# A change to a kernel

A Trainium2 kernel in raw Bass. Each change is traced through the code before it is run; then its result is given, and at the end why.

## The inputs

From the reference program:

~~~python
kernel_name = 'mk_seq_preln_d2_jaxref_r4_5b9f25'
~~~

The reference program's inputs, by name, type and shape:

~~~text
L0_attn_x: float32 [2, 2048, 256]
L0_attn_norm_w: float32 [256]
L0_attn_norm_b: float32 [256]
L0_attn_W_in: float32 [256, 1024]
L0_attn_conv_w: float32 [512, 1, 4]
L0_attn_conv_b: float32 [512]
L0_attn_W_x: float32 [512, 96]
L0_attn_W_dt: float32 [64, 512]
L0_attn_b_dt: float32 [512]
L0_attn_A_log: float32 [512, 16]
L0_attn_D: float32 [512]
L0_attn_W_out: float32 [512, 256]
L0_ffn_sim_matrix: float32 [256, 16]
L0_ffn_gates: float32 [16]
L0_ffn_q_proj: float32 [16, 256, 64]
L0_ffn_k_proj: float32 [16, 256, 64]
L0_ffn_v_proj: float32 [16, 256, 64]
L0_ffn_o_proj: float32 [16, 64, 256]
L1_attn_Wq: float32 [256, 256]
L1_attn_bq: float32 [256]
L1_attn_Wk: float32 [64, 256]
L1_attn_bk: float32 [64]
L1_attn_Wv: float32 [64, 256]
L1_attn_bv: float32 [64]
L1_attn_Wo: float32 [256, 256]
L1_attn_bo: float32 [256]
L1_ffn_q_proj_w: float32 [128, 256]
L1_ffn_router_w: float32 [48, 128]
L1_ffn_aux_keys: float32 [1024, 128]
L1_ffn_aux_values: float32 [1024, 256]
L1_ffn_reliability_mask: float32 [1024]
L1_ffn_unc_w1: float32 [64, 256]
L1_ffn_unc_b1: float32 [64]
L1_ffn_unc_w2: float32 [1, 64]
L1_ffn_unc_b2: float32 [1]
L1_ffn_gate_w1: float32 []
L1_ffn_gate_bias: float32 []
~~~

## The kernel

This version passes the check below. Parts that the changes do not touch are left out, as marked.

~~~python
import numpy as np
import concourse.bass as bass
from concourse import mybir
from contextlib import ExitStack
FP32 = mybir.dt.float32
BF16 = mybir.dt.bfloat16
ALU = mybir.AluOpType
ACT = mybir.ActivationFunctionType
AXIS_X = mybir.AxisListType.X
ds = bass.ds
B, L, D = 2, 2048, 256
T = B * L
TILE = 128
NT = T // TILE
CH = 512
TPC = CH // TILE
NCH = T // CH
CPB = L // CH
KD = D // 128
DI, DTR, NS, KC = 512, 64, 16, 4
NDI = DI // 128
EPS = 1e-5
class Chain:
    def __init__(self, eng, sem, base=0):
        self.eng, self.sem, self.base, self.n = eng, sem, base, 0
    def mark(self, ins):
        ins.then_inc(self.sem, 1)
        self.n += 1
    def wait(self):
        self.eng.wait_ge(self.sem, self.base + self.n)
    def step(self, ins):
        self.mark(ins)
        self.wait()
# ... lines 34 to 37 left out
    def sb(self, name, shape, dt=FP32):
        return self.enter_context(self.nc.sbuf_tensor(f"{self.name}_{name}", shape, dt))
    def ps(self, name, shape, dt=FP32):
        return self.enter_context(self.nc.psum_tensor(f"{self.name}_{name}", shape, dt))
    def sem(self, name):
        self.sems.append(self.nc.alloc_semaphore(f"{self.name}_{name}"))
        return self.sems[-1]
# ... lines 45 to 48 left out
def chunk_layernorm(nc, ch, xin, xout, st, pow_in, pow_out, var_ready, rstd_ready, nth):
    for j in range(TPC):
        ch.mark(nc.vector.bn_stats(st[:, j, 0:6], xin[:, j, :]))
    ch.wait()
    me, mo, ve, vo = (st[:, :, k] for k in (1, 4, 2, 5))
    mean, diff = st[:, :, 6], st[:, :, 7]
    ch.mark(nc.vector.tensor_tensor(mean, me, mo, ALU.add))
    ch.mark(nc.vector.tensor_tensor(diff, me, mo, ALU.subtract))
    ch.step(nc.vector.tensor_tensor(pow_in[:, 0:TPC], ve, vo, ALU.add))
    ch.mark(nc.vector.tensor_scalar(mean, mean, 0.5, None, ALU.mult))
    ch.mark(nc.vector.tensor_tensor(diff, diff, diff, ALU.mult))
    ch.step(nc.vector.tensor_scalar(pow_in[:, 0:TPC], pow_in[:, 0:TPC], 1.0 / D, EPS, ALU.mult, ALU.add))
    nc.vector.scalar_tensor_tensor(pow_in[:, 0:TPC], diff, 0.25, pow_in[:, 0:TPC], ALU.mult, ALU.add).then_inc(var_ready, 1)
    ch.eng.wait_ge(rstd_ready, nth)
    for j in range(TPC):
        ch.mark(nc.vector.tensor_scalar(xout[:, j, :], xin[:, j, :], st[:, j, 6:7], pow_out[:, j:j + 1], ALU.subtract, ALU.mult))
CHUNK_LN_MARKS = TPC + 6 + TPC
def at_least(eng, sem, value):
    if not isinstance(value, int) or value > 0:
        eng.wait_ge(sem, value)
def mamba_front(nc, a):
    with Scope(nc, "front") as s:
        x, xr, xn = (s.sb(n, [128, 2, TPC, D]) for n in ("x", "xr", "xn"))
        st = s.sb("st", [128, 2, TPC, 6])
        mean, var, rstd, both, shift, grow = (s.sb(n, [128, 2, TPC]) for n in ("mean", "var", "rstd", "both", "shift", "grow"))
        sq, diff, mhalf = (s.sb(n, [128, TPC]) for n in ("sq", "diff", "mhalf"))
        ident = s.sb("ident", [128, 128])
        w_in = s.sb("w_in", [128, KD, 2 * DI])
# ... lines 77 to 86 left out
        pT = s.ps("pT", [128, KD, CH])
# ... lines 88 to 90 left out
        w_loaded, in_loaded, xr_out, u_out, g_out, d_out, bc_out = (s.sem(n) for n in (
            "w_loaded", "in_loaded", "xr_out", "u_out", "g_out", "d_out", "bc_out"))
# ... lines 93 to 96 left out
        dbl_psum, dbl_ready, dt_psum, dt_relu, dt_read, exp_ready, log_ready, d_ready = (s.sem(n) for n in (
            "dbl_psum", "dbl_ready", "dt_psum", "dt_relu", "dt_read", "exp_ready", "log_ready", "d_ready"))
        x_view = a["x"].rearrange("(n p) d -> p n d", p=128)
        xr_view = a["xr"].rearrange("(n p) d -> p n d", p=128)
        uT_view, gT_view, dT_view = (a[n].rearrange("(m p) t -> p m t", p=128) for n in ("uT", "gT", "dT"))
        WLOADS = 7
        with nc.Block() as block:
# ... lines 104 to 199 left out
                def statistics(c):
                    dve.wait_ge(x_in[c % 2], (c // 2 + 1) * 16)
                    at_least(dve, scale_ready, c - 1)
                    for j in range(TPC):
                        nc.vector.bn_stats(st[:, c % 2, j, :], x[:, c % 2, j, :]).then_inc(stats_ready, 1)
                def normalize(c):
                    dve.wait_ge(scale_ready, c + 1)
                    at_least(dve, xnT_psum, c - 1)
                    for j in range(TPC):
                        ins = nc.vector.tensor_scalar(xn[:, c % 2, j, :], x[:, c % 2, j, :], mean[:, c % 2, j:j + 1], both[:, c % 2, j:j + 1], ALU.subtract, ALU.mult)
                    ins.then_inc(xn_ready, 1)
# ... lines 211 to 255 left out
                def move_in(c):
                    act.wait_ge(xnT_psum, c + 1)
                    at_least(act, z_psum, (c - 1) * NDI)
                    for k in range(KD):
                        nc.scalar.activation(xnT[:, c % 2, k, :], pT[:, k, :], ACT.Identity, bias=norm_b[:, k:k + 1], scale=norm_w[:, k:k + 1]).then_inc(xnT_ready, 1)
# ... lines 261 to 316 left out
            def _(pe):
# ... lines 318 to 345 left out
                for c in range(NCH):
# ... lines 347 to 350 left out
                    for m in range(NDI):
                        pe.wait_ge(u_ready, c * NDI + m + 1)
                        ins = nc.tensor.matmul(pDBL[0:DTR + 2 * NS, :], w_x[:, m, :], uT[:, m, :], start=(m == 0), stop=(m == NDI - 1))
# ... lines 354 to 364 left out
def selective_scan(nc, a):
# ... lines 366 to 369 left out
    BQ = NS // 4
# ... lines 371 to 374 left out
    with Scope(nc, "scan") as s:
        ident = s.sb("ident", [128, 128])
# ... lines 377 to 389 left out
        unit_in, g_in, y_out = ([s.sem(f"{n}_{par}") for par in ("even", "odd")] for n in ("unit_in", "g_in", "y_out"))
        b_in = [[s.sem(f"b_in_{par}{i}") for i in range(4)] for par in ("even", "odd")]
# ... lines 392 to 394 left out
        dT_view, uT_view, gT_view, yT_view = (a[n].rearrange("(m p) t -> p m t", p=128) for n in ("dT", "uT", "gT", "yT"))
        BC = a["BC"]
        with nc.Block() as block:
            @block.sync
            def _(sp):
# ... lines 400 to 406 left out
                def load_b(u, i):
                    src = BC[i * BQ:(i + 1) * BQ, u * CH:(u + 1) * CH]
# ... lines 409 to 438 left out
            def _(pool):
# ... lines 440 to 444 left out
                for u in range(UNITS):
                    for n in range(NS):
                        pool.wait_ge(du_ready, u + 1)
                        pool.wait_ge(b_in[u % 2][n // BQ], (u // 2 + 1) * 16)
                        G = u * NS + n
# ... lines 450 to 455 left out
            def _(act):
# ... lines 457 to 467 left out
                for k in range(LAST * NDI):
# ... lines 469 to 474 left out
                    if k == 1:
# ... lines 476 to 478 left out
                        nc.scalar.activation(c_t[:].rearrange("p t n -> p (t n)"), hT[:, 1, :], ACT.Copy).then_inc(c_ready, 1)
# ... lines 480 to 485 left out
            def _(dve):
# ... lines 487 to 491 left out
                def keep_state(G):
                    dve.wait_ge(scan_done, (G + 1) * NDI)
                    nc.vector.reduce_max(states[:, G % NS, :], h[:, G % NH, :, CH - 1:CH], AXIS_X).then_inc(state_kept, 1)
# ... lines 495 to 512 left out
            def _(pe):
# ... lines 514 to 520 left out
                def add(i):
# ... lines 522 to 526 left out
                    for m in range(NDI):
                        last = nc.tensor.matmul(y_acc[:, m, tile * 128:(tile + 1) * 128], hcT[:, i % NHC, m * 128:(m + 1) * 128], ident[:],
# ... lines 529 to 536 left out
                for t in range(NT):
                    last = nc.tensor.transpose(hT[:, 1, t * NS:(t + 1) * NS], c_rows[:, t * 128:(t + 1) * 128], ident[0:NS, 0:NS])
                last.then_inc(c_psum, 1)
                added = 0
                for i in range(LAST * TPC):
                    G, tile = divmod(i, TPC)
                    u, n = divmod(G, G_UNIT)
# ... lines 544 to 546 left out
                    ready = u * I_UNIT if u and i % I_UNIT < HOLD else i - 1
                    for _ in range(2):
                        if added < ready:
                            add(added)
                            added += 1
                    if tile == TPC - 1 and n in D_AT:
                        skip(u, D_AT.index(n))
                for i in range(added, LAST * TPC):
                    add(i)
        s.clear()
NE, HD = 16, 64
QKV = 3 * HD
def expert_front(nc, a):
    with Scope(nc, "moe") as s:
        w_out = s.sb("w_out", [128, NDI, D])
        w_qkv = s.sb("w_qkv", [128, KD, NE * QKV])
        sim, sim_sq = s.sb("sim", [128, KD, NE]), s.sb("sim_sq", [128, KD, NE])
        sim_inv, sim_eps = s.sb("sim_inv", [128, NE]), s.sb("sim_eps", [128, NE])
        gate_sig = s.sb("gate_sig", [128, NE])
        expert_no = s.sb("expert_no", [128, NE])
        ident, ones, mhalf = s.sb("ident", [128, 128]), s.sb("ones", [128, 128]), s.sb("mhalf", [128, NE])
        yT, xr = s.sb("yT", [128, NDI, CH]), s.sb("xr", [128, TPC, D])
# ... lines 569 to 681 stand in the diff
                    ch.mark(nc.vector.tensor_scalar(gated[:], logit[:], 0.0, None, ALU.max))
# ... lines 683 to 695 stand in the diff
                        ch.mark(nc.vector.tensor_scalar(fall[:, j, :], expert_no[:], top_f[:, j, 0:1], idle[:, j:j + 1], ALU.is_equal, ALU.mult))
                    for j in range(TPC):
                        ch.mark(nc.vector.tensor_scalar(fall2[:, j, :], expert_no[:], top_f[:, j, 1:2], idle[:, j:j + 1], ALU.is_equal, ALU.mult))
                    ch.wait()
                    ch.step(nc.vector.tensor_tensor(active[:], active[:], fall[:], ALU.add))
                    ch.step(nc.vector.tensor_tensor(active[:], active[:], fall2[:], ALU.add))
                    dve.wait_ge(exp_ready, c + 1)
# ... lines 703 to 804 stand in the diff
                    last.then_inc(xT_psum, 1)
                def logits(c):
                    pe.wait_ge(xT_ready, (c + 1) * KD)
# ... lines 808 to 861 stand in the diff
    GRP = CH // TILE
    SCALE = float(HD) ** -0.5
    KO = NE * HD // 128
    with Scope(nc, "causal") as s:
        ident, above = s.sb("ident", [128, 128]), s.sb("above", [128, 128])
        w_o = s.sb("w_o", [128, KO, D])
        qT, kT = s.sb("qT", [HD, L]), s.sb("kT", [HD, L])
        v, rw, x = s.sb("v", [128, QT, HD]), s.sb("rw", [128, QT, NE]), s.sb("x", [128, QT, D])
        probs = s.sb("probs", [128, 2, L])
        probsT = s.sb("probsT", [128, 2, CH])
        smax, nmax, ssum, rsum = (s.sb(n, [128, QT]) for n in ("smax", "nmax", "ssum", "rsum"))
        attn, mixed = s.sb("attn", [128, 2, HD]), s.sb("mixed", [128, 2, NE, HD])
        mixedT = s.sb("mixedT", [128, KO, TILE])
        pS = s.ps("pS", [128, L])
        pT = s.ps("pT", [128, 2, CH])
        pA, pO = s.ps("pA", [128, CH]), s.ps("pO", [128, CH])
        w_in, qk_in, v_in, rw_in, x_in, x_out = (s.sem(n) for n in ("w_in", "qk_in", "v_in", "rw_in", "x_in", "x_out"))
        (s_psum, masked, max_ready, nmax_ready, exp_done, mT_psum, mT_moved, pT_psum, pT_moved, attn_psum, rsum_ready, attn_ready,
         mix_ready, o_psum, x_ready) = (s.sem(n) for n in (
             "s_psum", "masked", "max_ready", "nmax_ready", "exp_done", "mT_psum", "mT_moved", "pT_psum", "pT_moved", "attn_psum", "rsum_ready",
             "attn_ready", "mix_ready", "o_psum", "x_ready"))
        rw_view, v_view, x1_view, x2_view = (a[n].rearrange("(n p) d -> p n d", p=128) for n in ("rw", "v0", "x1", "x2"))
# ... lines 884 to 893 left out
        assert len(uses) % 2 == 0
        def bank(kind, n):
            return uses.index((kind, n)) % 2
        with nc.Block() as block:
            @block.sync
            def _(sp):
                def load_qk(b):
                    sp.dma_start(qT[:], a["qkT"][0:HD, ds(b * L, L)]).then_inc(qk_in, 16)
                    sp.dma_start(kT[:], a["qkT"][HD:2 * HD, ds(b * L, L)]).then_inc(qk_in, 16)
                def load_v(b):
                    sp.dma_start(v[:], v_view[:, ds(b * QT, QT), :]).then_inc(v_in, 16)
                def load_rw(b):
                    sp.dma_start(rw[:], rw_view[:, ds(b * QT, QT), :]).then_inc(rw_in, 16)
                def load_x(b):
                    sp.dma_start(x[:], x1_view[:, ds(b * QT, QT), :]).then_inc(x_in, 16)
                def store_x(b):
                    n = QT // QUARTERS
                    for i in range(QUARTERS):
                        sp.wait_ge(x_ready, b * QT + (i + 1) * n)
                        sp.dma_start(x2_view[:, ds(b * QT + i * n, n), :], x[:, i * n:(i + 1) * n, :]).then_inc(x_out, 16)
                load_qk(0)
                sp.dma_start(above[:], a["above"]).then_inc(w_in, 16)
                sp.dma_start(ident[:], a["ident"]).then_inc(w_in, 16)
                load_v(0)
                load_rw(0)
                sp.dma_start(w_o[:], a["w_o"].rearrange("(m p) n -> p m n", p=128)).then_inc(w_in, 16)
                load_x(0)
                with sp.Fori(0, B - 1) as b:
# ... lines 922 to 925 left out
                    sp.wait_ge(mix_ready, (b + 1) * QT)
# ... lines 927 to 933 left out
            def _(dve):
                with dve.Fori(0, B) as b:
                    def peak(qt):
# ... lines 937 to 940 left out
                        nc.vector.reduce_max(smax[:, qt:qt + 1], pS[:, 0:(qt + 1) * 128], AXIS_X).then_inc(max_ready, 1)
# ... lines 942 to 979 left out
            def _(act):
# ... lines 981 to 998 left out
            def _(pe):
                with pe.Fori(0, B) as b:
# ... lines 1001 to 1007 left out
                    def bank_free(kind, n):
                        at = uses.index((kind, n)) - 2
                        if at < 0:
                            pe.wait_ge(mT_moved, b * 2 * QT)
                        elif uses[at][0] == "m":
                            pe.wait_ge(mT_moved, b * 2 * QT + uses[at][1] + 1)
                        else:
                            pe.wait_ge(pT_moved, b * PER_B + uses[at][1] + 1)
                    def mixed_transposes(t):
                        pe.wait_ge(mix_ready, b * QT + t + 1)
                        src = mixed[:, t % 2, :, :].rearrange("p e d -> p (e d)")
# ... lines 1019 to 1024 left out
                    def outputs(t, m0, m1):
                        for m in range(m0, m1):
# ... lines 1027 to 1030 left out
                            ins = nc.tensor.matmul(pO[:, 0:D], mixedT[:, m, :], w_o[:, m, :], start=(m == 0), stop=(m == KO - 1))
# ... lines 1032 to 1071 left out
NH, NKV, HW = 16, 4, 16
KVD = NKV * HW
def rotary_front(nc, a):
    with Scope(nc, "rot") as s:
# ... lines 1076 to 1078 left out
        ident, mhalf = s.sb("ident", [128, 128]), s.sb("mhalf", [128, TPC])
# ... lines 1080 to 1083 left out
        x, xh = s.sb("x", [128, 2, TPC, D]), s.sb("xh", [128, TPC, D])
        st, var, rstd = s.sb("st", [128, TPC, 8]), s.sb("var", [128, TPC]), s.sb("rstd", [128, TPC])
        xT = s.sb("xT", [128, 2, KD, CH])
# ... lines 1087 to 1089 left out
        pP = s.ps("pP", [128, 4, CH])
        pT = s.ps("pT", [128, KD, CH])
        pV = s.ps("pV", [128, CH])
        w_in = s.sem("w_in")
# ... lines 1094 to 1096 left out
             "dve_sem", "half_set", "var_ready", "rstd_ready", "xh_ready", "xT_psum", "xT_ready", "p_psum", "straight_ready",
             "crossed_ready", "q_ready", "part0", "part1", "rest_ready", "part2", "v_psum", "v_ready", "parts_out", "v_out"))
        x_view, v_view = (a[n].rearrange("(n p) d -> p n d", p=128) for n in ("x2", "v1"))
        W = D + KVD
        NW = 9
# ... lines 1102 to 1135 left out
                def root(c):
                    pool.wait_ge(var_ready, c + 1)
                    nc.gpsimd.tensor_tensor(rstd[:], var[:], mhalf[:], ALU.pow).then_inc(rstd_ready, 1)
# ... lines 1139 to 1185 left out
                def move_in(c, par):
                    act.wait_ge(xT_psum, c + 1)
                    at_least(act, v_psum, c - 1)
                    for k in range(KD):
                        nc.scalar.activation(xT[:, par, k, :], pT[:, k, :], ACT.Copy).then_inc(xT_ready, 1)
# ... lines 1191 to 1234 left out
def full_attention(nc, a):
    G = NH // NKV
# ... lines 1237 to 1273 left out
        ident, ident_bf = s.sb("ident", [128, 128]), s.sb("ident_bf", [128, 128], BF16)
# ... lines 1275 to 1292 left out
        kmax_in, kexp_in, v_in = ([s.sem(f"{n}_{par}") for par in ("even", "odd")] for n in ("kmax_in", "kexp_in", "v_in"))
# ... lines 1294 to 1296 left out
        peak_ready, parts_ready, split_sem, inv_ready, ctx_ready = (s.sem(n) for n in ("peak_ready", "parts_ready", "split_sem", "inv_ready", "ctx_ready"))
        v_view = a["v1"].rearrange("(n p) d -> p n d", p=128)
# ... lines 1299 to 1466 left out
                def bank_free(item, u, start, end):
                    p = UNIT.index(item) - EB
                    prior, v = (UNIT[p], u) if p >= 0 else (UNIT[p + P_UNIT], u - 1)
                    if (start and p < 0) or gone(prior, start and p >= 0, end and p >= 0):
                        return
                    if prior[0] == "e":
                        at_least(pe, exp_done, v * E_UNIT + prior[1] + 1)
                    elif prior[0] == "row":
                        at_least(pe, row_moved, of_unit(prior, v) * G + prior[1] + 1)
                    else:
                        at_least(pe, out_moved, v)
# ... lines 1478 to 1559 left out
BOT, RD, NK, TOP, UH = 128, 48, 1024, 8, 64
def key_lookup(nc, a):
    KV = NK // 128
    GONE = -3.0e38
    with Scope(nc, "look") as s:
        ident, ones, mhalf = s.sb("ident", [128, 128]), s.sb("ones", [128, 128]), s.sb("mhalf", [128, TPC])
# ... lines 1566 to 1572 left out
        ctxT, xT = s.sb("ctxT", [128, KD, CH]), s.sb("xT", [128, KD, CH])
        x3, xh = s.sb("x3", [128, TPC, D]), s.sb("xh", [128, TPC, D])
        st, var, rstd, st_h = s.sb("st", [128, TPC, 8]), s.sb("var", [128, TPC]), s.sb("rstd", [128, TPC]), s.sb("st_h", [128, TPC, 6])
        query, h1 = s.sb("query", [BOT, CH]), s.sb("h1", [UH, CH])
        top, ntop = s.sb("top", [128, 2, TOP]), s.sb("ntop", [128, 2])
        left, expd, weight = s.sb("left", [128, 2, NK]), s.sb("expd", [128, 2, NK]), s.sb("weight", [128, 2, NK])
# ... lines 1579 to 1582 left out
        mean_v, var_v, tmp_v, logv, gate = (s.sb(n, [128, NT]) for n in ("mean_v", "var_v", "tmp_v", "logv", "gate"))
# ... lines 1584 to 1586 left out
        pT = s.ps("pT", [128, 2, CH])
        pL, pX = s.ps("pL", [128, CH]), s.ps("pX", [128, CH])
        w_in = s.sem("w_in")
        c_in = s.sem("c_in")
        dve_sem, const_set, biased, var_ready, rstd_ready = (s.sem(n) for n in ("dve_sem", "const_set", "biased", "var_ready", "rstd_ready"))
        ctx_psum, xh_psum, wt_psum, ctx_moved, xh_moved, wt_moved = (s.sem(n) for n in ("ctx_psum", "xh_psum", "wt_psum", "ctx_moved", "xh_moved", "wt_moved"))
        x3_psum, query_psum, rq_psum, h1_psum, learn_psum = (s.sem(n) for n in ("x3_psum", "query_psum", "rq_psum", "h1_psum", "learn_psum"))
        x3_ready, xh_ready, query_ready, rq_ready, h1_ready = (s.sem(n) for n in ("x3_ready", "xh_ready", "query_ready", "rq_ready", "h1_ready"))
        s_psum, ntop_ready, left_ready, exp_ready, weight_ready, look_psum, look_ready = (s.sem(n) for n in (
            "s_psum", "ntop_ready", "left_ready", "exp_ready", "weight_ready", "look_psum", "look_ready"))
# ... lines 1597 to 1602 left out
        NW = 16
        HIGH = 64
        with nc.Block() as block:
# ... lines 1606 to 1640 left out
            KEEP_MARKS = TPC + 2
            TILE_MARKS = 2
# ... lines 1643 to 1650 left out
                def normalize(c, base):
                    ch = Chain(dve, dve_sem, base)
                    dve.wait_ge(x3_ready, (c + 1) * TPC)
                    at_least(dve, xh_psum, c)
                    chunk_layernorm(nc, ch, x3, xh, st, var, rstd, var_ready, rstd_ready, c + 1)
                    ch.wait()
                    dve.sem_inc(xh_ready, 1)
                    assert ch.n == CHUNK_LN_MARKS
# ... lines 1659 to 1993 left out
    a['expert_no'] = np.tile(np.arange(16, dtype=np.float32), (128, 1))
# ... lines 1995 to 2031 left out
~~~

## The check

Each version is built for the chip and then run in the instruction-level simulator with its race detector on. The run must end, and the outputs must be finite and agree with the reference within bounds. A version can fail by a data race, a semaphore race, a deadlock, NaN or inf, wrong values, a read of memory that it has not written, or a refusal by the build. The simulator fills memory that was never written with NaN and refuses most reads of bytes that still belong to an earlier tile. The race detector takes semaphore waits and drains, with what follows from them, as order. Queue order serves between TensorE's matmuls and transposes, except in the row-tile case below; on another engine it does not order a compute instruction's write after an earlier compute instruction's read, whatever the distance. It also counts as data races, when nothing orders them, two engines on one PSUM bank and 32-partition quadrant, reads included; two matmuls from different row tiles of one tiling mode into one bank and quadrant; and two Pool instructions in which different Q7 cores both read or both write the same 16 partitions, the cores being counted from each operand's start partition. A wait on an engine's compute instruction covers its earlier compute instructions. Most reads of SBUF or PSUM bytes last written under another tensor's name are refused, padding included.

## Change 1, to the kernel above

~~~diff
--- before.py
+++ after.py
@@ -569,113 +569,142 @@
         x1, xh, sq = s.sb("x1", [128, TPC, D]), s.sb("xh", [128, TPC, D]), s.sb("sq", [128, D])
         st, var, rstd = s.sb("st", [128, TPC, 8]), s.sb("var", [128, TPC]), s.sb("rstd", [128, TPC])
         ssq, ssq_clamped, inv_norm = s.sb("ssq", [128, TPC]), s.sb("ssq_clamped", [128, TPC]), s.sb("inv_norm", [128, TPC])
-        xT = s.sb("xT", [128, KD, CH])
-        logit, gated, active, shifted, expd, rw = (s.sb(n, [128, TPC, NE]) for n in ("logit", "gated", "active", "shifted", "expd", "rw"))
+        xT = s.sb("xT", [128, 2, KD, CH])
+        rw = s.sb("rw", [128, 2, TPC, NE])
+        logit, gated, active, shifted, expd = (s.sb(n, [128, TPC, NE]) for n in ("logit", "gated", "active", "shifted", "expd"))
         top, top_idx, top_f = s.sb("top", [128, TPC, 8]), s.sb("top_idx", [128, TPC, 8], mybir.dt.uint32), s.sb("top_f", [128, TPC, 8])
         fall, fall2 = s.sb("fall", [128, TPC, NE]), s.sb("fall2", [128, TPC, NE])
         gmax, idle, total = s.sb("gmax", [128, TPC]), s.sb("idle", [128, TPC]), s.sb("total", [128, TPC])
         acc = s.sb("acc", [128, TPC, 2, QKV])
-        mixed = s.sb("mixed", [128, TPC, QKV])
+        mixed = s.sb("mixed", [128, 2, TPC, QKV])
         qkT = s.sb("qkT", [128, CH])
         NP = 4
         pP = s.ps("pP", [128, NP, CH])
         pT = s.ps("pT", [128, KD, CH])
         pX = s.ps("pX", [128, CH])
         pQK = s.ps("pQK", [128, CH])
-        w_loaded, y_in, x1_out, rw_out, qk_out, v_out = (s.sem(n) for n in ("w_loaded", "y_in", "x1_out", "rw_out", "qk_out", "v_out"))
-        dve_sem, const_set, sim_ready, ssq_ready = (s.sem(n) for n in ("dve_sem", "const_set", "sim_ready", "ssq_ready"))
-        x1_psum, x1_ready, var_ready, rstd_ready, xh_ready, norm_ready, inv_ready = (s.sem(n) for n in (
-            "x1_psum", "x1_ready", "var_ready", "rstd_ready", "xh_ready", "norm_ready", "inv_ready"))
-        xT_psum, xT_ready, lg_psum, lg_read, shift_ready, exp_ready, rw_ready = (s.sem(n) for n in (
-            "xT_psum", "xT_ready", "lg_psum", "lg_read", "shift_ready", "exp_ready", "rw_ready"))
-        p_psum, p_read, mix_ready, qk_psum, qk_ready, sim_psum, simsq_ready, sig_ready, pow_sim, pow_sim_in = (s.sem(n) for n in (
-            "p_psum", "p_read", "mix_ready", "qk_psum", "qk_ready", "sim_psum", "simsq_ready", "sig_ready", "pow_sim", "pow_sim_in"))
+        sim_in, y_in, w_in, ident_in, aux_in, qkv_in = (s.sem(n) for n in ("sim_in", "y_in", "w_in", "ident_in", "aux_in", "qkv_in"))
+        x1_out, qk_out = s.sem("x1_out"), s.sem("qk_out")
+        rw_out, v_out = ([s.sem(f"{n}_{par}") for par in ("even", "odd")] for n in ("rw_out", "v_out"))
+        const_set, simsq_ready, sim_psum, eps_ready, pow_sim, sim_ready, sig_ready = (s.sem(n) for n in (
+            "const_set", "simsq_ready", "sim_psum", "eps_ready", "pow_sim", "sim_ready", "sig_ready"))
+        x1_psum, x1_ready, ln_step, var_ready, rstd_ready, xh_ready, norm_ready, ssq_ready, inv_ready = (s.sem(n) for n in (
+            "x1_psum", "x1_ready", "ln_step", "var_ready", "rstd_ready", "xh_ready", "norm_ready", "ssq_ready", "inv_ready"))
+        xT_psum, xT_ready, lg_psum, lg_read, gate_step, shift_ready, exp_ready, rw_ready = (s.sem(n) for n in (
+            "xT_psum", "xT_ready", "lg_psum", "lg_read", "gate_step", "shift_ready", "exp_ready", "rw_ready"))
+        p_psum, acc_step, mix_ready, qk_psum, qk_ready = (s.sem(n) for n in ("p_psum", "acc_step", "mix_ready", "qk_psum", "qk_ready"))
         yT_view = a["yT"].rearrange("(m p) t -> p m t", p=128)
         xr_view, x1_view, rw_view, v_view = (a[n].rearrange("(n p) d -> p n d", p=128) for n in ("xr", "x1", "rw", "v0"))
         PAIRS = NE // 2
         BANKS = TPC * PAIRS
-        NW = 7
+        SPLIT = 3
+        LN_STEPS = TPC + 6
+        GATE_A = 3 + 2 * TPC
+        GATE = GATE_A + 7 + 2 * TPC
         with nc.Block() as block:
             @block.sync
             def _(sp):
-                for dst, src in ((ident[:], a["ident"]), (w_out[:], a["W_out"].rearrange("(m p) n -> p m n", p=128)),
-                                 (sim[:], a["sim"].rearrange("(k p) n -> p k n", p=128)),
-                                 (gate_sig[:], a["gates"].broadcast_to([128, NE])),
-                                 (expert_no[:], a["expert_no"]), (w_qkv[:, 0, :], a["w_qkv"][0:128, :]), (w_qkv[:, 1, :], a["w_qkv"][128:256, :])):
-                    sp.dma_start(dst, src).then_inc(w_loaded, 16)
+                def load_y(c):
+                    sp.dma_start(yT[:], yT_view[:, :, c * CH:(c + 1) * CH]).then_inc(y_in, 16)
+                    sp.dma_start(xr[:], xr_view[:, c * TPC:(c + 1) * TPC, :]).then_inc(y_in, 16)
+                def store_x1(c):
+                    sp.wait_ge(x1_ready, (c + 1) * TPC)
+                    sp.dma_start(x1_view[:, c * TPC:(c + 1) * TPC, :], x1[:]).then_inc(x1_out, 16)
+                def store_rw(c):
+                    sp.wait_ge(rw_ready, c + 1)
+                    sp.dma_start(rw_view[:, c * TPC:(c + 1) * TPC, :], rw[:, c % 2, :, :]).then_inc(rw_out[c % 2], 16)
+                def store_v(c):
+                    sp.wait_ge(mix_ready, (c + 1) * TPC)
+                    sp.dma_start(v_view[:, c * TPC:(c + 1) * TPC, :], mixed[:, c % 2, :, 2 * HD:QKV]).then_inc(v_out[c % 2], 16)
+                def store_qk(c):
+                    sp.wait_ge(qk_ready, c + 1)
+                    sp.dma_start(a["qkT"][:, c * CH:(c + 1) * CH], qkT[:]).then_inc(qk_out, 16)
+                sp.dma_start(sim[:], a["sim"].rearrange("(k p) n -> p k n", p=128)).then_inc(sim_in, 16)
                 sp.dma_start(yT[:], yT_view[:, :, 0:CH]).then_inc(y_in, 16)
+                sp.dma_start(w_out[:], a["W_out"].rearrange("(m p) n -> p m n", p=128)).then_inc(w_in, 16)
                 sp.dma_start(xr[:], xr_view[:, 0:TPC, :]).then_inc(y_in, 16)
-                def stores(c, more):
-                    sp.wait_ge(x1_ready, (c + 1) * TPC)
-                    sp.dma_start(x1_view[:, ds(c * TPC, TPC), :], x1[:]).then_inc(x1_out, 16)
-                    if more:
-                        sp.dma_start(yT[:], yT_view[:, :, ds((c + 1) * CH, CH)]).then_inc(y_in, 16)
-                        sp.dma_start(xr[:], xr_view[:, ds((c + 1) * TPC, TPC), :]).then_inc(y_in, 16)
-                    sp.wait_ge(rw_ready, c + 1)
-                    sp.dma_start(rw_view[:, ds(c * TPC, TPC), :], rw[:]).then_inc(rw_out, 16)
-                def qkv_stores(c):
-                    sp.wait_ge(mix_ready, (c + 1) * TPC)
-                    sp.dma_start(v_view[:, ds(c * TPC, TPC), :], mixed[:, :, 2 * HD:QKV]).then_inc(v_out, 16)
-                    sp.wait_ge(qk_ready, c + 1)
-                    sp.dma_start(a["qkT"][:, ds(c * CH, CH)], qkT[:]).then_inc(qk_out, 16)
-                stores(0, True)
-                with sp.Fori(1, NCH - 1) as c:
-                    sp.wait_ge(x1_ready, (c + 1) * TPC)
-                    sp.dma_start(x1_view[:, ds(c * TPC, TPC), :], x1[:]).then_inc(x1_out, 16)
-                    sp.dma_start(yT[:], yT_view[:, :, ds((c + 1) * CH, CH)]).then_inc(y_in, 16)
-                    sp.dma_start(xr[:], xr_view[:, ds((c + 1) * TPC, TPC), :]).then_inc(y_in, 16)
-                    qkv_stores(c - 1)
-                    sp.wait_ge(rw_ready, c + 1)
-                    sp.dma_start(rw_view[:, ds(c * TPC, TPC), :], rw[:]).then_inc(rw_out, 16)
-                c = NCH - 1
-                sp.wait_ge(x1_ready, (c + 1) * TPC)
-                sp.dma_start(x1_view[:, ds(c * TPC, TPC), :], x1[:]).then_inc(x1_out, 16)
-                qkv_stores(c - 1)
-                sp.wait_ge(rw_ready, c + 1)
-                sp.dma_start(rw_view[:, ds(c * TPC, TPC), :], rw[:]).then_inc(rw_out, 16)
-                qkv_stores(c)
-                for sem in (x1_out, rw_out, v_out, qk_out):
+                sp.dma_start(ident[:], a["ident"]).then_inc(ident_in, 16)
+                sp.dma_start(gate_sig[:], a["gates"].broadcast_to([128, NE])).then_inc(aux_in, 16)
+                sp.dma_start(expert_no[:], a["expert_no"]).then_inc(aux_in, 16)
+                for k in range(KD):
+                    sp.dma_start(w_qkv[:, k, :], a["w_qkv"][k * 128:(k + 1) * 128, :]).then_inc(qkv_in, 16)
+                store_x1(0)
+                load_y(1)
+                store_rw(0)
+                for c in range(NCH):
+                    if c:
+                        store_qk(c - 1)
+                    if c + 1 < NCH:
+                        store_x1(c + 1)
+                    if c + 2 < NCH:
+                        load_y(c + 2)
+                    store_v(c)
+                    if c + 1 < NCH:
+                        store_rw(c + 1)
+                store_qk(NCH - 1)
+                for sem in (x1_out, qk_out):
                     sp.wait_ge(sem, 16 * NCH)
+                for sem in (*rw_out, *v_out):
+                    sp.wait_ge(sem, 16 * NCH // 2)
             @block.gpsimd
             def _(pool):
+                def root(c):
+                    pool.wait_ge(var_ready, c + 1)
+                    nc.gpsimd.tensor_tensor(rstd[:], var[:], mhalf[:, 0:TPC], ALU.pow).then_inc(rstd_ready, 1)
                 nc.gpsimd.memset(mhalf[:], -0.5).then_inc(const_set, 1)
                 nc.gpsimd.memset(ones[:], 1.0).then_inc(const_set, 1)
                 pool.wait_ge(const_set, 2)
-                pool.wait_ge(pow_sim_in, 1)
+                pool.wait_ge(eps_ready, 1)
                 nc.gpsimd.tensor_tensor(sim_inv[:], sim_eps[:], mhalf[:], ALU.pow).then_inc(pow_sim, 1)
-                with pool.Fori(0, NCH) as c:
-                    pool.wait_ge(var_ready, c + 1)
-                    nc.gpsimd.tensor_tensor(rstd[:], var[:], mhalf[:, 0:TPC], ALU.pow).then_inc(rstd_ready, 1)
+                for c in range(NCH):
+                    root(c)
                     pool.wait_ge(ssq_ready, c + 1)
-                    pool.wait_ge(lg_read, c * TPC)
+                    at_least(pool, lg_read, c * TPC)
                     nc.gpsimd.tensor_tensor(inv_norm[:], ssq_clamped[:], mhalf[:, 0:TPC], ALU.pow).then_inc(inv_ready, 1)
-            HEAD = CHUNK_LN_MARKS
-            GATE = 10 + 4 * TPC
-            MIX = 2 * PAIRS * TPC
             @block.vector
             def _(dve):
-                def head(c, base):
-                    ch = Chain(dve, dve_sem, base)
-                    dve.wait_ge(y_in, (c + 1) * 32)
-                    dve.wait_ge(x1_out, c * 16)
-                    for j in range(TPC):
+                def add_x(c, j0):
+                    if j0 == 0:
+                        dve.wait_ge(y_in, (c + 1) * 32)
+                        at_least(dve, x1_out, c * 16)
+                    for j in (j0, j0 + 1):
                         dve.wait_ge(x1_psum, c * TPC + j + 1)
                         nc.vector.tensor_tensor(x1[:, j, :], pX[:, (j % 2) * D:(j % 2 + 1) * D], xr[:, j, :], ALU.add).then_inc(x1_ready, 1)
+                def statistics(c):
+                    ch = Chain(dve, ln_step, c * LN_STEPS)
                     dve.wait_ge(x1_ready, (c + 1) * TPC)
-                    dve.wait_ge(xT_psum, c)
-                    dve.wait_ge(norm_ready, c * TPC)
-                    chunk_layernorm(nc, ch, x1, xh, st, var, rstd, var_ready, rstd_ready, c + 1)
+                    at_least(dve, xh_ready, c * TPC)
+                    for j in range(TPC):
+                        ch.mark(nc.vector.bn_stats(st[:, j, 0:6], x1[:, j, :]))
                     ch.wait()
-                    dve.sem_inc(xh_ready, 1)
-                    assert ch.n == HEAD, ch.n
+                    me, mo, ve, vo = (st[:, :, k] for k in (1, 4, 2, 5))
+                    mean, diff = st[:, :, 6], st[:, :, 7]
+                    at_least(dve, rstd_ready, c)
+                    ch.mark(nc.vector.tensor_tensor(mean, me, mo, ALU.add))
+                    ch.mark(nc.vector.tensor_tensor(diff, me, mo, ALU.subtract))
+                    ch.step(nc.vector.tensor_tensor(var[:], ve, vo, ALU.add))
+                    ch.mark(nc.vector.tensor_scalar(mean, mean, 0.5, None, ALU.mult))
+                    ch.mark(nc.vector.tensor_tensor(diff, diff, diff, ALU.mult))
+                    ch.step(nc.vector.tensor_scalar(var[:], var[:], 1.0 / D, EPS, ALU.mult, ALU.add))
+                    nc.vector.scalar_tensor_tensor(var[:], diff, 0.25, var[:], ALU.mult, ALU.add).then_inc(var_ready, 1)
+                    assert ch.n == LN_STEPS
+                def normalize(c):
+                    dve.wait_ge(rstd_ready, c + 1)
+                    at_least(dve, xT_psum, c)
+                    at_least(dve, norm_ready, c * TPC)
+                    for j in range(TPC):
+                        nc.vector.tensor_scalar(xh[:, j, :], x1[:, j, :], st[:, j, 6:7], rstd[:, j:j + 1], ALU.subtract, ALU.mult).then_inc(xh_ready, 1)
                 def clamp(c):
                     dve.wait_ge(norm_ready, (c + 1) * TPC)
-                    dve.wait_ge(inv_ready, c)
+                    at_least(dve, inv_ready, c)
                     nc.vector.tensor_scalar(ssq_clamped[:], ssq[:], 1e-24, None, ALU.max).then_inc(ssq_ready, 1)
-                def gate(c, base):
-                    ch = Chain(dve, dve_sem, base)
+                def gate_a(c):
+                    ch = Chain(dve, gate_step, c * GATE)
                     dve.wait_ge(lg_psum, c + 1)
                     dve.wait_ge(inv_ready, c + 1)
+                    if c == 0:
+                        dve.wait_ge(sig_ready, 1)
+                    at_least(dve, rw_ready, c)
                     for j in range(TPC):
                         nc.vector.scalar_tensor_tensor(logit[:, j, :], pX[:, j * NE:(j + 1) * NE], inv_norm[:, j:j + 1], gate_sig[:], ALU.mult, ALU.subtract).then_inc(lg_read, 1)
                     dve.wait_ge(lg_read, (c + 1) * TPC)
@@ -683,13 +712,16 @@
                     for j in range(TPC):
                         ch.mark(nc.vector.max(top[:, j, :], logit[:, j, :]))
                     ch.wait()
+                    ch.mark(nc.vector.reduce_max(gmax[:], gated[:], AXIS_X))
                     ch.mark(nc.vector.tensor_scalar(active[:], gated[:], 0.0, None, ALU.is_gt))
-                    ch.mark(nc.vector.reduce_max(gmax[:], gated[:], AXIS_X))
                     for j in range(TPC):
                         ch.mark(nc.vector.max_index(top_idx[:, j, :], top[:, j, :], logit[:, j, :]))
                     ch.wait()
-                    dve.wait_ge(exp_ready, c)
                     nc.vector.tensor_tensor(shifted[:], gated[:], gmax[:, :].unsqueeze(2).broadcast_to([128, TPC, NE]), ALU.subtract).then_inc(shift_ready, 1)
+                    assert ch.n == GATE_A
+                def gate_b(c):
+                    ch = Chain(dve, gate_step, c * GATE + GATE_A)
+                    ch.wait()
                     ch.mark(nc.vector.tensor_scalar(idle[:], gmax[:], 0.0, None, ALU.is_le))
                     ch.step(nc.vector.tensor_copy(top_f[:], top_idx[:]))
                     for j in range(TPC):
@@ -703,102 +735,116 @@
                     ch.step(nc.vector.tensor_tensor(expd[:], expd[:], active[:], ALU.mult))
                     ch.step(nc.vector.reduce_sum(total[:], expd[:], AXIS_X))
                     ch.step(nc.vector.reciprocal(total[:], total[:]))
-                    dve.wait_ge(rw_out, c * 16)
-                    nc.vector.tensor_tensor(rw[:], expd[:], total[:, :].unsqueeze(2).broadcast_to([128, TPC, NE]), ALU.mult).then_inc(rw_ready, 1)
-                    dve.wait_ge(rw_ready, c + 1)
-                    assert ch.n == GATE, ch.n
-                def mix(c, j, base):
-                    ch = Chain(dve, dve_sem, base + j * 2 * PAIRS)
-                    for e in range(NE):
+                    at_least(dve, rw_out[c % 2], c // 2 * 16)
+                    nc.vector.tensor_tensor(rw[:, c % 2, :, :], expd[:], total[:, :].unsqueeze(2).broadcast_to([128, TPC, NE]), ALU.mult).then_inc(rw_ready, 1)
+                    assert GATE_A + ch.n == GATE, ch.n
+                def mix(c, j, e0, e1):
+                    first = (c * TPC + j) * NE
+                    if j == 0 and e0 == 0:
+                        dve.wait_ge(rw_ready, c + 1)
+                    for e in range(e0, e1):
                         bank = (j * PAIRS + e // 2) % NP
                         src = pP[:, bank, (e % 2) * QKV:(e % 2 + 1) * QKV]
                         dst = acc[:, j, e % 2, :]
                         if e % 2 == 0:
                             dve.wait_ge(p_psum, c * BANKS + j * PAIRS + e // 2 + 1)
                         if e < 2:
-                            ins = nc.vector.tensor_scalar(dst, src, rw[:, j, e:e + 1], None, ALU.mult)
+                            at_least(dve, mix_ready, (c - 1) * TPC + j + 1)
+                            nc.vector.tensor_scalar(dst, src, rw[:, c % 2, j, e:e + 1], None, ALU.mult).then_inc(acc_step, 1)
                         else:
-                            dve.wait_ge(dve_sem, ch.base + e - 1)
-                            ins = nc.vector.scalar_tensor_tensor(dst, src, rw[:, j, e:e + 1], dst, ALU.mult, ALU.add)
-                        ch.mark(ins)
-                    ch.wait()
-                    if j == 0:
-                        dve.wait_ge(qk_psum, c)
-                        dve.wait_ge(v_out, c * 16)
-                    nc.vector.tensor_tensor(mixed[:, j, :], acc[:, j, 0, :], acc[:, j, 1, :], ALU.add).then_inc(mix_ready, 1)
-                dve.wait_ge(w_loaded, 16 * NW)
+                            dve.wait_ge(acc_step, first + e - 1)
+                            nc.vector.scalar_tensor_tensor(dst, src, rw[:, c % 2, j, e:e + 1], dst, ALU.mult, ALU.add).then_inc(acc_step, 1)
+                    if e1 == NE:
+                        dve.wait_ge(acc_step, first + NE)
+                        if j == 0:
+                            at_least(dve, qk_psum, c - 1)
+                            at_least(dve, v_out[c % 2], c // 2 * 16)
+                        nc.vector.tensor_tensor(mixed[:, c % 2, j, :], acc[:, j, 0, :], acc[:, j, 1, :], ALU.add).then_inc(mix_ready, 1)
+                dve.wait_ge(sim_in, 16)
                 nc.vector.tensor_tensor(sim_sq[:], sim[:], sim[:], ALU.mult).then_inc(simsq_ready, 1)
                 dve.wait_ge(sim_psum, 1)
-                nc.vector.tensor_scalar(sim_eps[:], pX[:, 0:NE], 1e-24, None, ALU.max).then_inc(pow_sim_in, 1)
+                nc.vector.tensor_scalar(sim_eps[:], pQK[:, 0:NE], 1e-24, None, ALU.max).then_inc(eps_ready, 1)
+                add_x(0, 0)
                 dve.wait_ge(pow_sim, 1)
                 for k in range(KD):
-                    ins = nc.vector.tensor_tensor(sim[:, k, :], sim[:, k, :], sim_inv[:], ALU.mult)
-                    ins.then_inc(sim_ready, 1)
-                head(0, 0)
+                    nc.vector.tensor_tensor(sim[:, k, :], sim[:, k, :], sim_inv[:], ALU.mult).then_inc(sim_ready, 1)
+                add_x(0, 2)
+                statistics(0)
+                normalize(0)
                 clamp(0)
-                dve.wait_ge(sig_ready, 1)
-                PER = GATE + MIX + HEAD
-                with dve.Fori(0, NCH - 1) as c:
-                    base = HEAD + c * PER
-                    gate(c, base)
-                    mix(c, 0, base + GATE)
-                    mix(c, 1, base + GATE)
-                    head(c + 1, base + GATE + 2 * PAIRS * 2)
-                    mix(c, 2, base + GATE + HEAD)
-                    clamp(c + 1)
-                    mix(c, 3, base + GATE + HEAD)
-                c, base = NCH - 1, HEAD + (NCH - 1) * PER
-                gate(c, base)
-                for j in range(TPC):
-                    mix(c, j, base + GATE)
+                dve.wait_ge(aux_in, 32)
+                gate_a(0)
+                gate_b(0)
+                for c in range(NCH):
+                    more = c + 1 < NCH
+                    mix(c, 0, 0, NE)
+                    if more:
+                        add_x(c + 1, 0)
+                    mix(c, 1, 0, NE)
+                    if more:
+                        add_x(c + 1, 2)
+                        statistics(c + 1)
+                    mix(c, 2, 0, 4)
+                    if more:
+                        normalize(c + 1)
+                    mix(c, 2, 4, NE)
+                    if more:
+                        clamp(c + 1)
+                    mix(c, 3, 0, 2 * SPLIT)
+                    if more:
+                        gate_a(c + 1)
+                    mix(c, 3, 2 * SPLIT, NE)
+                    if more:
+                        gate_b(c + 1)
             @block.scalar
             def _(act):
-                def head(c):
-                    act.wait_ge(xh_ready, c + 1)
-                    act.wait_ge(ssq_ready, c)
+                def squares(c):
+                    at_least(act, ssq_ready, c)
                     for j in range(TPC):
-                        if j:
-                            act.wait_ge(norm_ready, c * TPC + j)
+                        act.wait_ge(xh_ready, c * TPC + j + 1)
+                        at_least(act, norm_ready, c * TPC + j)
                         nc.scalar.activation(sq[:], xh[:, j, :], ACT.Square, accum_out=ssq[:, j:j + 1]).then_inc(norm_ready, 1)
                 def move_in(c):
                     act.wait_ge(xT_psum, c + 1)
-                    act.wait_ge(p_psum, c * BANKS)
+                    at_least(act, p_psum, (c - 1) * BANKS)
                     for k in range(KD):
-                        nc.scalar.activation(xT[:, k, :], pT[:, k, :], ACT.Copy).then_inc(xT_ready, 1)
-                def gate(c):
+                        nc.scalar.activation(xT[:, c % 2, k, :], pT[:, k, :], ACT.Copy).then_inc(xT_ready, 1)
+                def exponent(c):
                     act.wait_ge(shift_ready, c + 1)
-                    act.wait_ge(rw_ready, c)
+                    at_least(act, rw_ready, c)
                     nc.scalar.activation(expd[:], shifted[:], ACT.Exp).then_inc(exp_ready, 1)
-                def qk(c):
+                def move_qk(c):
                     act.wait_ge(qk_psum, c + 1)
-                    act.wait_ge(qk_out, c * 16)
+                    at_least(act, qk_out, c * 16)
                     nc.scalar.activation(qkT[:], pQK[:], ACT.Copy).then_inc(qk_ready, 1)
-                act.wait_ge(w_loaded, 16 * NW)
+                act.wait_ge(aux_in, 32)
                 nc.scalar.activation(gate_sig[:], gate_sig[:], ACT.Sigmoid).then_inc(sig_ready, 1)
-                head(0)
-                with act.Fori(0, NCH - 1) as c:
-                    move_in(c)
-                    gate(c)
-                    head(c + 1)
-                    qk(c)
-                move_in(NCH - 1)
-                gate(NCH - 1)
-                qk(NCH - 1)
+                squares(0)
+                move_in(0)
+                exponent(0)
+                for c in range(NCH):
+                    if c:
+                        move_qk(c - 1)
+                    if c + 1 < NCH:
+                        squares(c + 1)
+                        move_in(c + 1)
+                        exponent(c + 1)
+                move_qk(NCH - 1)
             @block.tensor
             def _(pe):
-                def head_x(c):
-                    pe.wait_ge(y_in, (c + 1) * 32)
-                    pe.wait_ge(lg_read, c * TPC)
-                    for j in range(TPC):
-                        if j == 2:
-                            pe.wait_ge(x1_ready, c * TPC + 2)
+                def head_x(c, j0):
+                    if j0 == 0:
+                        pe.wait_ge(y_in, (c + 1) * 32)
+                        at_least(pe, lg_read, c * TPC)
+                    else:
+                        pe.wait_ge(x1_ready, c * TPC + 2)
+                    for j in (j0, j0 + 1):
                         for m in range(NDI):
                             last = nc.tensor.matmul(pX[:, (j % 2) * D:(j % 2 + 1) * D], yT[:, m, j * 128:(j + 1) * 128], w_out[:, m, :], start=(m == 0), stop=(m == NDI - 1))
-                        if j % 2:
-                            last.then_inc(x1_psum, 2)
+                    last.then_inc(x1_psum, 2)
                 def head_t(c):
-                    pe.wait_ge(xh_ready, c + 1)
-                    pe.wait_ge(xT_ready, c * KD)
+                    pe.wait_ge(xh_ready, (c + 1) * TPC)
+                    at_least(pe, xT_ready, c * KD)
                     for j in range(TPC):
                         for k in range(KD):
                             last = nc.tensor.transpose(pT[:, k, j * 128:(j + 1) * 128], xh[:, j, k * 128:(k + 1) * 128], ident[:])
@@ -808,54 +854,52 @@
                     pe.wait_ge(x1_ready, (c + 1) * TPC)
                     for j in range(TPC):
                         for k in range(KD):
-                            last = nc.tensor.matmul(pX[:, j * NE:(j + 1) * NE], xT[:, k, j * 128:(j + 1) * 128], sim[:, k, :], start=(k == 0), stop=(k == KD - 1))
+                            last = nc.tensor.matmul(pX[:, j * NE:(j + 1) * NE], xT[:, c % 2, k, j * 128:(j + 1) * 128], sim[:, k, :], start=(k == 0), stop=(k == KD - 1))
                     last.then_inc(lg_psum, 1)
-                def products(c, j):
-                    for pr in range(PAIRS):
-                        n = j * PAIRS + pr
-                        bank_free(c, n)
+                def products(c, j, p0, p1):
+                    for pr in range(p0, p1):
+                        n = c * BANKS + j * PAIRS + pr
+                        at_least(pe, acc_step, 2 * (n - NP + 1))
                         for k in range(KD):
-                            last = nc.tensor.matmul(pP[:, n % NP, 0:2 * QKV], xT[:, k, j * 128:(j + 1) * 128], w_qkv[:, k, pr * 2 * QKV:(pr + 1) * 2 * QKV], start=(k == 0), stop=(k == KD - 1))
+                            last = nc.tensor.matmul(pP[:, n % NP, 0:2 * QKV], xT[:, c % 2, k, j * 128:(j + 1) * 128], w_qkv[:, k, pr * 2 * QKV:(pr + 1) * 2 * QKV], start=(k == 0), stop=(k == KD - 1))
                         last.then_inc(p_psum, 1)
-                def bank_free(c, n):
-                    PER = GATE + MIX + HEAD
-                    if n >= NP:
-                        j, pr = divmod(n - NP, PAIRS)
-                        past_head = HEAD if (j >= 2) else 0
-                        if isinstance(c, int) and c == NCH - 1:
-                            past_head = 0
-                        pe.wait_ge(dve_sem, HEAD + c * PER + GATE + past_head + j * 2 * PAIRS + 2 * pr + 2)
-                    else:
-                        pe.wait_ge(mix_ready, c * TPC)
-                def qk(c):
+                def turn_qk(c):
                     pe.wait_ge(mix_ready, (c + 1) * TPC)
-                    pe.wait_ge(qk_ready, c)
+                    at_least(pe, qk_ready, c)
                     for j in range(TPC):
-                        last = nc.tensor.transpose(pQK[:, j * 128:(j + 1) * 128], mixed[:, j, 0:128], ident[:])
+                        last = nc.tensor.transpose(pQK[:, j * 128:(j + 1) * 128], mixed[:, c % 2, j, 0:128], ident[:])
                     last.then_inc(qk_psum, 1)
-                pe.wait_ge(w_loaded, 16 * NW)
                 pe.wait_ge(const_set, 2)
                 pe.wait_ge(simsq_ready, 1)
                 for k in range(KD):
-                    last = nc.tensor.matmul(pX[:, 0:NE], ones[:], sim_sq[:, k, :], start=(k == 0), stop=(k == KD - 1))
+                    last = nc.tensor.matmul(pQK[:, 0:NE], ones[:], sim_sq[:, k, :], start=(k == 0), stop=(k == KD - 1))
                 last.then_inc(sim_psum, 1)
+                pe.wait_ge(w_in, 16)
+                head_x(0, 0)
+                head_x(0, 2)
+                pe.wait_ge(ident_in, 16)
+                head_t(0)
                 pe.wait_ge(sim_ready, KD)
-                head_x(0)
-                head_t(0)
-                with pe.Fori(0, NCH - 1) as c:
-                    logits(c)
-                    products(c, 0)
-                    products(c, 1)
-                    head_x(c + 1)
-                    products(c, 2)
-                    head_t(c + 1)
-                    products(c, 3)
-                    qk(c)
-                c = NCH - 1
-                logits(c)
-                for j in range(TPC):
-                    products(c, j)
-                qk(c)
+                logits(0)
+                pe.wait_ge(qkv_in, 16 * KD)
+                for c in range(NCH):
+                    more = c + 1 < NCH
+                    products(c, 0, 0, PAIRS)
+                    if more:
+                        head_x(c + 1, 0)
+                    if c:
+                        turn_qk(c - 1)
+                    products(c, 1, 0, PAIRS)
+                    if more:
+                        head_x(c + 1, 2)
+                    products(c, 2, 0, PAIRS)
+                    if more:
+                        head_t(c + 1)
+                    products(c, 3, 0, SPLIT)
+                    if more:
+                        logits(c + 1)
+                    products(c, 3, SPLIT, PAIRS)
+                turn_qk(NCH - 1)
         s.clear()
 def causal_attention(nc, a):
     QT = L // TILE
~~~

### Trace

1. Hunks, all in `expert_front`.
- Buffers: `xT`, `rw`, `mixed` gain a parity axis. `w_loaded` splits into `sim_in`, `w_in`, `ident_in`, `aux_in`, `qkv_in`; `dve_sem` into `ln_step`, `gate_step`, `acc_step`; `rw_out`, `v_out` become pairs.
- SP: unrolled, reordered. Pool: unrolled. DVE: `head` becomes `add_x`, `statistics`, `normalize`; `gate` starts as `gate_a`.
- Second hunk: `gmax` moves first, `dve.wait_ge(exp_ready, c)` goes, `gate_b` begins.
- Third hunk: `mix` takes ranges; the `sim_sq` sum moves from `pX` to `pQK`; ACT and `head_x` are reordered.
- Fourth hunk: `products` waits on `acc_step`; `turn_qk(c - 1)` runs one chunk late.

2. Constants: NCH = 8, TPC = 4, PAIRS = 8, BANKS = 32, GATE_A = 11, GATE = 26. `statistics` marks 4 + 6 = 10 = LN_STEPS. `gate_a` marks gated 1, max 4, gmax and active 2, max_index 4: 11. `gate_b` marks 2 + 4 + 4 + 2 + 3 = 15; one left-out line, the first `for j` header, carries no mark. 11 + 15 = 26, the old 10 + 4·4. The asserts hold. PSUM remains 4 + 2 + 1 + 1 banks. SBUF grows by 4096 + 256 + 3072 bytes per partition. The semaphores number about 41.

3. DMA semaphores. `y_in` is always waited at multiples of 32. `load_y(c + 2)` follows `store_x1(c + 1)`, whose wait `x1_ready >= (c+2)*4` follows DVE's `y_in` wait, its `xr` reads, and through `x1_psum` PE's `yT` reads and `y_in` wait. So no load overtakes a waiter. `aux_in` 32 and `qkv_in` 32 are full counts. `x1_out`: `add_x(c, 0)` waits 16c, and store c needs that add, so one store is in flight. `rw_out[c % 2]`: `gate_b(2)` waits 16, `gate_b(7)` waits 48 on the odd semaphore; finals are `16 * 8 // 2` = 64. `v_out` follows the same arithmetic. `qk_out` at 16c precedes `move_qk(c)`, which store c needs.

4. Prologue. PE reads `sim_sq` after `simsq_ready`, `w_out` after `w_in`, `ident` after `ident_in`, `sim` after `sim_ready` 2, `w_qkv` after `qkv_in`. DVE overwrites `sim` after its own `sim_sq` read: `sim_psum` follows `simsq_ready`, so ordered. `pQK[:, 0:NE]` is read before `turn_qk(0)`: `eps_ready` → `pow_sim` → DVE → `mix_ready`. `expert_no` is read after `aux_in` 32, `gate_sig` after `sig_ready`.

5. Bank `pX`: can PE and DVE meet? `head_x(c, 0)` waits `lg_read >= 4c`; the increment of 2 sits on the last matmul, so `add_x` waits 4c+1 and 4c+2 are both met only after both halves. `head_x(c, 2)` waits `x1_ready >= 4c+2`; `logits(c)` waits `x1_ready >= 4c+4`; `gate_a` waits `lg_psum`. The wait at 4c+1 is crossed by one instruction's jump of 2, so only one increment can meet it. Closed.

6. Bank ring `pP`. Product n = 4 waits `acc_step >= 2`, both reads of bank 0 from n = 0. For c = 1, n = 32 waits 58, pair 28 done, bank 0. n = 255 waits 504, pair 251, bank 3. DVE's bank `(j*8 + e//2) % 4` equals `n % 4` as 32 divides by 4. In `mix`, `first + e - 1` covers instruction e−2, the last writer of `dst`. The e < 2 write waits `mix_ready >= (c-1)*4 + j + 1`, the previous reader of `acc[:, j]`.

7. DVE same-engine hazards. `x1` written by `add_x(c+1)` after `normalize(c)` read it: PE's `head_x(c+1, 0)` waited `lg_read`, which follows `lg_psum`, `xT_ready`, `xT_psum`, `xh_ready >= 4(c+1)`; DVE's own waits in `gate_a(c)` carry the same. `st` is covered by `xh_ready >= 4c`; `var` by `rstd_ready >= c`. `mean` is read in `normalize` after `rstd_ready`, which follows `var_ready`, a later DVE instruction than the 0.5 scaling. Pool's `rstd` rewrite follows `var_ready` c+1, after the `xh_ready` wait. `xh` rewrite waits `xT_psum >= c` and `norm_ready >= 4c`.

8. The removed `exp_ready` wait: `shifted` is rewritten in `gate_a(c)` after ACT's read in c−1. `at_least(dve, rw_ready, c)` follows `gate_b(c-1)`, which waited `exp_ready >= c`. That wait also covers earlier reads of `logit`, `gated`, `gmax`, `active`, `top_idx`. `gate_b` rewrites of `idle`, `top_f`, `fall`, `total` come after it too. The removed trailing `rw_ready` wait reappears at `mix(c, 0, 0)`. `rw[:, c % 2]` was last read by `mix(c-2)`, covered by later `acc_step` waits.

9. Parity buffers. `move_in(c)` writes `xT[c % 2]` after `p_psum >= (c-1)*32`: for c = 2, 32, all products of chunk 0, with `logits(0)` earlier on PE. `mixed[c % 2]` waits `qk_psum >= c-1`, that is `turn_qk(c-2)`, and the `v_out` of c−2. `products(c)` reads `xT` after `logits(c)` waited `xT_ready`. `pT` is guarded by `xT_ready >= 2c` and `xT_psum`; `pQK` by `qk_ready >= c` and `qk_psum`. `sq` rewrites wait `norm_ready >= 4c + j`, `ssq` waits `ssq_ready >= c`, `expd` waits `rw_ready >= c`.

10. Deadlock, trip c. PE `products(c, 0)` needs `mix(c, 0)` up to pair 3, which needs `rw_ready` and `mix_ready` from the previous trip and `p_psum` of pairs 0 to 3. `head_x(c+1, 0)` needs `lg_read` (previous trip) and `load_y(c+1)`. SP issues that after `store_qk(c-2)` and `store_x1(c)`; `turn_qk(c-2)` ran in PE trip c−1, and `move_qk(c-2)` opens ACT trip c−1 after `exponent(c-1)`, needing `store_qk(c-3)`, earlier on SP. Live. `add_x(c+1, 0)` needs `store_x1(c)`, likewise. `turn_qk(c-1)` needs `mix_ready >= 4c`, finished.

11. Continuing. `products(c, 1)` starts needing pair 4 of j = 0, done; its later pairs need `mix(c, 1)`, after `add_x(c+1, 0)`, already fed. `head_x(c+1, 2)` feeds `add_x(c+1, 2)`. `products(c, 2)` pairs 4 to 7 need pairs 0 to 3 of j = 2; between them `normalize(c+1)` needs Pool's `root(c+1)`, `xT_psum >= c+1` and `squares(c)`, none needing later PE work. `clamp(c+1)` needs `squares(c+1)`, behind `move_qk(c-1)`: `turn_qk(c-1)` is done, `store_qk(c-2)` issued. `products(c, 3, 0, 3)` needs pairs 4 to 6 of j = 2. `logits(c+1)` needs `move_in(c+1)`, with `p_psum >= 32c` met. `gate_a(c+1)` follows `mix(c, 3, 0, 6)`, whose three pairs PE issued before `logits`. Pool's `inv_norm` waits `lg_read >= 4(c+1)`, from the previous trip.

12. SP order: `store_qk(c-1)`, `store_x1(c+1)`, `load_y(c+2)`, `store_v(c)`, `store_rw(c+1)`. Does `mix(c)` need anything behind `store_v(c)`? It needs `store_v(c-2)`; `gate_b(c+1)` needs `store_rw(c-1)`; both earlier. `store_qk(c-1)` needs ACT past `exponent(c)`, from DVE's previous trip. In the last trip `turn_qk(7)`, `move_qk(7)`, `store_qk(7)` bring `qk_out` to 128.

13. Weighing. No unordered access, miscount or cycle turned up, and the arithmetic is the old one. The riskiest new access is ACT's write of `xT[:, c % 2]` while products of the other parity run, closed by `at_least(act, p_psum, (c - 1) * BANKS)`. The remaining risk lies in the longer transitive orders of step 7. The forecast is a pass.

Verdict before the run: it passes the check (chance of passing: 82 in 100).

### Result

The version passed the check. It also gave the right result on a Trainium2 chip.

## Why change 1 passed

A near version failed with a semaphore race:

~~~text
SemaphoreRace: DVE (I-13738) waits for semaphore $109 moe_v_out >= 16, which can be met by SP (I-12990) (incremented it to 16) and also by SP (I-13000) (incremented it to 32): on hardware the wait may pass after either.
~~~

From that version to this one:

~~~diff
--- before.py
+++ after.py
@@ -585,5 +585,6 @@
         pQK = s.ps("pQK", [128, CH])
         sim_in, y_in, w_in, ident_in, aux_in, qkv_in = (s.sem(n) for n in ("sim_in", "y_in", "w_in", "ident_in", "aux_in", "qkv_in"))
-        x1_out, rw_out, qk_out, v_out = (s.sem(n) for n in ("x1_out", "rw_out", "qk_out", "v_out"))
+        x1_out, qk_out = s.sem("x1_out"), s.sem("qk_out")
+        rw_out, v_out = ([s.sem(f"{n}_{par}") for par in ("even", "odd")] for n in ("rw_out", "v_out"))
         const_set, simsq_ready, sim_psum, eps_ready, pow_sim, sim_ready, sig_ready = (s.sem(n) for n in (
             "const_set", "simsq_ready", "sim_psum", "eps_ready", "pow_sim", "sim_ready", "sig_ready"))
@@ -612,8 +613,8 @@
                 def store_rw(c):
                     sp.wait_ge(rw_ready, c + 1)
-                    sp.dma_start(rw_view[:, c * TPC:(c + 1) * TPC, :], rw[:, c % 2, :, :]).then_inc(rw_out, 16)
+                    sp.dma_start(rw_view[:, c * TPC:(c + 1) * TPC, :], rw[:, c % 2, :, :]).then_inc(rw_out[c % 2], 16)
                 def store_v(c):
                     sp.wait_ge(mix_ready, (c + 1) * TPC)
-                    sp.dma_start(v_view[:, c * TPC:(c + 1) * TPC, :], mixed[:, c % 2, :, 2 * HD:QKV]).then_inc(v_out, 16)
+                    sp.dma_start(v_view[:, c * TPC:(c + 1) * TPC, :], mixed[:, c % 2, :, 2 * HD:QKV]).then_inc(v_out[c % 2], 16)
                 def store_qk(c):
                     sp.wait_ge(qk_ready, c + 1)
@@ -642,6 +643,8 @@
                         store_rw(c + 1)
                 store_qk(NCH - 1)
-                for sem in (x1_out, rw_out, v_out, qk_out):
+                for sem in (x1_out, qk_out):
                     sp.wait_ge(sem, 16 * NCH)
+                for sem in (*rw_out, *v_out):
+                    sp.wait_ge(sem, 16 * NCH // 2)
             @block.gpsimd
             def _(pool):
@@ -733,5 +736,5 @@
                     ch.step(nc.vector.reduce_sum(total[:], expd[:], AXIS_X))
                     ch.step(nc.vector.reciprocal(total[:], total[:]))
-                    at_least(dve, rw_out, (c - 1) * 16)
+                    at_least(dve, rw_out[c % 2], c // 2 * 16)
                     nc.vector.tensor_tensor(rw[:, c % 2, :, :], expd[:], total[:, :].unsqueeze(2).broadcast_to([128, TPC, NE]), ALU.mult).then_inc(rw_ready, 1)
                     assert GATE_A + ch.n == GATE, ch.n
@@ -756,5 +759,5 @@
                         if j == 0:
                             at_least(dve, qk_psum, c - 1)
-                            at_least(dve, v_out, (c - 1) * 16)
+                            at_least(dve, v_out[c % 2], c // 2 * 16)
                         nc.vector.tensor_tensor(mixed[:, c % 2, j, :], acc[:, j, 0, :], acc[:, j, 1, :], ALU.add).then_inc(mix_ready, 1)
                 dve.wait_ge(sim_in, 16)
~~~

The exposed place is the completion count of the stores from the newly double-buffered `mixed`. With two parities, `store_v(0)` can still be in flight when `store_v(1)` is issued: that store waits only `mix_ready >= 8`. In the near version both raise one `v_out`, and `at_least(dve, v_out, (c - 1) * 16)` is 16 at c = 2. The message names that wait, DVE I-13738, met by I-12990 or I-13000, likely `store_v(0)` and `store_v(1)`. The overwrite of `mixed[:, 0]` could then start while store 0 still reads it.

The rule is in the Trainium skill, "DMA: Bandwidth & Descriptors": DMAs in flight on one semaphore can fill each other's count, so each in-flight slot needs its own. The message agrees.

Here `v_out[c % 2]` with `c // 2 * 16` closes it: `store_v(2)` waits `mix_ready >= 12`, which follows DVE's wait for 16 in `mix(2, 0, 0, NE)`, so only `store_v(0)` can meet that wait. `rw_out[c % 2]` works alike through `rw_ready`. The kernel before the change could keep one `v_out`: `dve.wait_ge(v_out, c * 16)` counted every store issued so far, and store c followed it through `mix_ready`. `x1_out` and `qk_out` still work that way.

The trace in hindsight. The forecast was right. Step 3 decided it: `rw_out[c % 2]` at 16, 48 and final 64 recount correctly, but `v_out`, the semaphore the near version failed on, got only "follows the same arithmetic", without the `mix_ready` order that keeps one store in flight. Step 13 named `xT` as riskiest instead. Step 2's "The semaphores number about 41" recounts: 6 + 2 + 4 + 7 + 9 + 8 + 5 = 41. Step 2 is false on "one left-out line, the first `for j` header": the second hunk of the diff prints that header as its last line, so no line of `gate_b` is left out, and its count of 15 marks stands. The result settles the step 7 doubt for the race detector: the transitive orders were accepted.

To carry over. When a buffer that a DMA stores from becomes double-buffered, check whether the next store can be issued before the reuse wait passes. If it can, its completion is not ordered after the completions that the wait counts, and the waiter does not already follow those completions in another way, a shared count can be met by the wrong DMA: the wait then needs a semaphore per slot, as here, or a count of every store issued so far.
